# A change to a kernel

A Trainium2 kernel in Tile for eight cores. Each change is traced through the code before it is run; then its result is given, and at the end why.

## The reference

~~~python
import numpy as np
import jax
import jax.numpy as jnp
def _softmax(x, axis=-1):
    return jax.nn.softmax(x, axis=axis)
def _gelu(x):
    return jax.nn.gelu(x, approximate=True)
def _silu(x):
    return jax.nn.silu(x)
def _sigmoid(x):
    return jax.nn.sigmoid(x)
def _layernorm(x, axis=-1, eps=1e-05):
    m = jnp.mean(x, axis=axis, keepdims=True)
    v = jnp.var(x, axis=axis, keepdims=True)
    return (x - m) / jnp.sqrt(v + eps)
def _scatter_add(tgt, idx, src, axis=0):
    return tgt.at[idx].add(src)
def _segment_sum(src, seg, n):
    return jax.ops.segment_sum(src, seg, n)
kernel_name = 'mk_macaron_d1_jaxref_r8_8a8c38'
def setup_float32(seed: int=0):
    np.random.seed(seed)
    _w = jnp.asarray
    def _L0_attn_setup():
        import jax, jax.numpy as jnp
        import numpy as np
        import math
        D_MODEL = 512
        N_HEADS = 32
        HEAD_DIM = D_MODEL // N_HEADS
        CLIP_QKV = 8.0
        ALIBI_BIAS_MAX = 8
        LN_EPS = 1e-05
        def _alibi_slopes(total_num_heads: int, alibi_bias_max: int) -> jnp.ndarray:
            next_p2 = 2 ** math.ceil(math.log2(total_num_heads))
            m = jnp.arange(1, next_p2 + 1, dtype=jnp.float32) * (alibi_bias_max / next_p2)
            slopes = 1.0 / jnp.power(2.0, m)
            if next_p2 != total_num_heads:
                slopes = jnp.concatenate([slopes[1::2], slopes[::2]])[:total_num_heads]
            return slopes
        def _layer_norm(x, w, b):
            mu = jnp.mean(x, axis=-1, keepdims=True)
            var = jnp.var(x, axis=-1, keepdims=True)
            return (x - mu) * jax.lax.rsqrt(var + LN_EPS) * w + b
        key = jax.random.key(0)
        k0, k1, k2 = jax.random.split(key, 3)
        B, S = (2, 256)
        return {'hidden_states': jax.random.normal(k0, (B, S, D_MODEL), dtype=jnp.float32), 'w_qkv': jax.random.normal(k1, (3 * D_MODEL, D_MODEL), dtype=jnp.float32) * 0.02, 'q_ln_w': jnp.ones((D_MODEL,), jnp.float32), 'q_ln_b': jnp.zeros((D_MODEL,), jnp.float32), 'k_ln_w': jnp.ones((D_MODEL,), jnp.float32), 'k_ln_b': jnp.zeros((D_MODEL,), jnp.float32), 'w_out': jax.random.normal(k2, (D_MODEL, D_MODEL), dtype=jnp.float32) * 0.02}
    _L0_attn_in = _L0_attn_setup()
    def _L0_ffn_setup():
        import jax, jax.numpy as jnp
        import numpy as np
        D_MODEL = 512
        D_FF = 1376
        key = jax.random.key(0)
        k1, k2, k3, k4 = jax.random.split(key, 4)
        x = jax.random.normal(k1, (2, 256, D_MODEL), dtype=jnp.float32)
        W_gate = jax.random.normal(k2, (D_FF, D_MODEL), dtype=jnp.float32) * D_MODEL ** (-0.5)
        W_up = jax.random.normal(k3, (D_FF, D_MODEL), dtype=jnp.float32) * D_MODEL ** (-0.5)
        W_down = jax.random.normal(k4, (D_MODEL, D_FF), dtype=jnp.float32) * D_FF ** (-0.5)
        return {'x': x, 'W_gate': W_gate, 'W_up': W_up, 'W_down': W_down}
    _L0_ffn_in = _L0_ffn_setup()
    _d = {'L0_attn_hidden_states': _L0_attn_in['hidden_states'], 'L0_attn_w_qkv': _L0_attn_in['w_qkv'], 'L0_attn_q_ln_w': _L0_attn_in['q_ln_w'], 'L0_attn_q_ln_b': _L0_attn_in['q_ln_b'], 'L0_attn_k_ln_w': _L0_attn_in['k_ln_w'], 'L0_attn_k_ln_b': _L0_attn_in['k_ln_b'], 'L0_attn_w_out': _L0_attn_in['w_out'], 'L0_ffn_W_gate': _L0_ffn_in['W_gate'], 'L0_ffn_W_up': _L0_ffn_in['W_up'], 'L0_ffn_W_down': _L0_ffn_in['W_down']}
    _x0 = _d['L0_attn_hidden_states']
    _d['L0_attn_hidden_states'] = jax.random.normal(jax.random.fold_in(jax.random.key(0), 1), (1, 1024, 512), dtype=_x0.dtype)
    del _x0
    return _d
def reference_float32(L0_attn_hidden_states, L0_attn_w_qkv, L0_attn_q_ln_w, L0_attn_q_ln_b, L0_attn_k_ln_w, L0_attn_k_ln_b, L0_attn_w_out, L0_ffn_W_gate, L0_ffn_W_up, L0_ffn_W_down):
    def _L0_attn_ref(hidden_states, w_qkv, q_ln_w, q_ln_b, k_ln_w, k_ln_b, w_out):
        import jax, jax.numpy as jnp
        import numpy as np
        import math
        D_MODEL = 512
        N_HEADS = 32
        HEAD_DIM = D_MODEL // N_HEADS
        CLIP_QKV = 8.0
        ALIBI_BIAS_MAX = 8
        LN_EPS = 1e-05
        def _alibi_slopes(total_num_heads: int, alibi_bias_max: int) -> jnp.ndarray:
            next_p2 = 2 ** math.ceil(math.log2(total_num_heads))
            m = jnp.arange(1, next_p2 + 1, dtype=jnp.float32) * (alibi_bias_max / next_p2)
            slopes = 1.0 / jnp.power(2.0, m)
            if next_p2 != total_num_heads:
                slopes = jnp.concatenate([slopes[1::2], slopes[::2]])[:total_num_heads]
            return slopes
        def _layer_norm(x, w, b):
            mu = jnp.mean(x, axis=-1, keepdims=True)
            var = jnp.var(x, axis=-1, keepdims=True)
            return (x - mu) * jax.lax.rsqrt(var + LN_EPS) * w + b
        B, S, D = hidden_states.shape
        qkv = jnp.einsum('bsd,ed->bse', hidden_states, w_qkv)
        qkv = jnp.clip(qkv, -CLIP_QKV, CLIP_QKV)
        q, k, v = jnp.split(qkv, 3, axis=-1)
        q = _layer_norm(q, q_ln_w, q_ln_b)
        k = _layer_norm(k, k_ln_w, k_ln_b)
        q = q.reshape(B, S, N_HEADS, HEAD_DIM)
        k = k.reshape(B, S, N_HEADS, HEAD_DIM)
        v = v.reshape(B, S, N_HEADS, HEAD_DIM)
        scale = HEAD_DIM ** (-0.5)
        scores = jnp.einsum('bqhd,bkhd->bhqk', q, k) * scale
        pos = jnp.arange(S)
        rel = pos[None, :] - pos[:, None]
        slopes = _alibi_slopes(N_HEADS, ALIBI_BIAS_MAX)
        bias = slopes[:, None, None] * rel.astype(jnp.float32)
        causal = rel <= 0
        scores = jnp.where(causal[None, None], scores + bias[None], -jnp.inf)
        probs = jax.nn.softmax(scores, axis=-1)
        attn = jnp.einsum('bhqk,bkhd->bqhd', probs, v).reshape(B, S, D)
        return jnp.einsum('bsd,ed->bse', attn, w_out)
    def _L0_ffn_ref(x, W_gate, W_up, W_down):
        import jax, jax.numpy as jnp
        import numpy as np
        D_MODEL = 512
        D_FF = 1376
        out_shape = x.shape[:-1] + (W_down.shape[0],)
        xf = x.reshape(-1, x.shape[-1])
        up = jnp.einsum('td,fd->tf', xf, W_up)
        gate = jax.nn.silu(jnp.einsum('td,fd->tf', xf, W_gate))
        h = gate * up
        y = jnp.einsum('tf,df->td', h, W_down)
        return y.reshape(out_shape)
    x = L0_attn_hidden_states
    x = x + 0.5 * _L0_ffn_ref(_layernorm(x, axis=-1), L0_ffn_W_gate, L0_ffn_W_up, L0_ffn_W_down)
    x = x + _L0_attn_ref(_layernorm(x, axis=-1), L0_attn_w_qkv, L0_attn_q_ln_w, L0_attn_q_ln_b, L0_attn_k_ln_w, L0_attn_k_ln_b, L0_attn_w_out)
    x = x + 0.5 * _L0_ffn_ref(_layernorm(x, axis=-1), L0_ffn_W_gate, L0_ffn_W_up, L0_ffn_W_down)
    return x
_drawn_inputs = setup_float32
def setup_float32(seed=0):
    import zlib
    import numpy as np
    out = dict(_drawn_inputs(seed))
    spreads = {'L0_attn_q_ln_w': (1.0, 0.6),
     'L0_attn_q_ln_b': (0.0, 0.8),
     'L0_attn_k_ln_w': (1.0, 0.6),
     'L0_attn_k_ln_b': (0.0, 0.8)}
    factors = {}
    for name, (base, spread) in spreads.items():
        noise = np.random.default_rng([zlib.crc32(name.encode()), seed]).standard_normal(out[name].shape)
        drawn = base * np.exp(spread * noise) if base else spread * noise
        out[name] = jnp.asarray(drawn.astype(out[name].dtype))
    for name, factor in factors.items():
        out[name] = (out[name] * factor).astype(out[name].dtype)
    return out
def setup_inputs():
    return {k: jnp.asarray(v).astype(jnp.bfloat16) for k, v in setup_float32(0).items()}
def reference(**inputs):
    out = reference_float32(**{k: v.astype(jnp.float32) for k, v in inputs.items()})
    return jax.tree.map(lambda v: v.astype(jnp.bfloat16), out)
~~~

## The kernel

This version passes the check below.

~~~python
import numpy as np
import ml_dtypes
from concourse import mybir
import concourse.bass as bass
from concourse.libnrt import PhysicalAddress, get_dma_mask_from_physical, logical_to_physical_core_id
from concourse.kernels.custom_comms.mesh import tile_mesh_alltoall_device
G = [list(range(8))]
MESH = ("core_a", "core_b", "hbm")
BF = mybir.dt.bfloat16
F32 = mybir.dt.float32
AF = mybir.ActivationFunctionType
AX = mybir.AxisListType
OP = mybir.AluOpType
EPS = 1e-5
NEG = -1.0e30
NT = 11
FSTART = [128 * i for i in range(8)] + [992, 1120, 1248]
def input_shard_spec():
    return {
        "L0_attn_hidden_states": (None, MESH, None),
        "L0_attn_q_ln_w": (MESH,),
        "L0_attn_q_ln_b": (MESH,),
        "L0_attn_k_ln_w": (MESH,),
        "L0_attn_k_ln_b": (MESH,),
    }
def _consts():
    bf = ml_dtypes.bfloat16
    pos = np.arange(1024)
    krows = np.stack([pos // 128 * 128, pos // 128 * 128, pos % 128, pos % 128]).astype(np.float32)
    slopes = np.zeros((8, 4, 4), np.float32)
    for core in range(8):
        for h in range(4):
            sl = np.float32(2.0 ** (-(core * 4 + h + 1) / 4.0))
            hi = np.float32(bf(sl))
            slopes[core, :, h] = [hi, np.float32(bf(sl - hi))] * 2
    return krows.astype(bf), slopes
def units_of(i):
    return [(0, 1), (2, 3)] if i < 4 else [(0,), (1,), (2,), (3,)]
def groups_of(i):
    if i == 4:
        return [((0, 1), "pe"), ((2,), "pe"), ((3,), "pe")]
    return [((0, 1), "dma"), ((2, 3), "dma")]
def attention_order(tiles=(3, 2, 7, 1, 6, 5, 4)):
    S1 = [("s1", (t, u)) for t in tiles for u in range(len(units_of(t)))]
    order, late = [], []
    pe = dve = act = dma = 0.0
    slots, bfree = [0.0] * 3, [0.0] * 2
    prep_done = (5.0, 0.6, 4.0, 2.6)
    left = {g: sum(len(groups_of(t)) for t in tiles if t // 2 == g) for g in range(4)}
    opened = set()
    SEM = 0.12
    while S1 or late:
        cand = []
        if S1:
            cand.append((max(pe, slots[0], prep_done[S1[0][1][0] // 2]), 0, S1[0]))
        if late:
            r, nm, ar = late[0]
            if nm == "ptr":
                r = max(r, slots[0])
            elif ar[0] // 2 not in opened:
                r = max(r, bfree[0])
            cand.append((max(pe, r), 1, (nm, ar)))
        st, _, (nm, ar) = min(cand)
        order.append((nm, ar))
        t, u = ar
        n = 128 * (t + 1)
        w = n + 128 if t == 1 else n
        if nm == "s1":
            S1.pop(0)
            heads = units_of(t)[u]
            pe = st + (len(heads) * (w + 128)) / 1400.0 + 0.05
            slots.pop(0)
            dve = max(dve, pe + SEM) + 0.065 + len(heads) * w * 0.00104
            act = max(act, dve + SEM) + len(heads) * (0.16 + w * 0.000833)
            slots.append(act + SEM)
            slots.sort()
            for g, (hs, how) in enumerate(groups_of(t)):
                if hs[-1] == heads[-1]:
                    if how == "pe":
                        late.append((act + SEM - 0.3, "ptr", (t, g)))
                    else:
                        dma = max(dma + 0.35, act + 1.5) + len(hs) * w * 0.000875
                        late.append((dma + 1.2, "pv", (t, g)))
        elif nm == "ptr":
            late.pop(0)
            cols = len(groups_of(t)[u][0]) * w
            pe = st + cols * 0.00052
            pool = slots
            pool.pop(0)
            dve = max(dve, pe + SEM) + 0.065 + cols * 0.00052
            pool.append(dve + SEM)
            pool.sort()
            late.append((dve + SEM, "pv", ar))
        else:
            late.pop(0)
            pe = st + 0.03 * len(groups_of(t)[u][0]) * (w // 128)
            if t // 2 not in opened:
                opened.add(t // 2)
                bfree.pop(0)
            left[t // 2] -= 1
            if left[t // 2] == 0:
                order.append(("fin", (t // 2,)))
                dve = max(dve, pe + SEM) + 0.45
                bfree.append(dve + SEM)
                bfree.sort()
        late.sort()
    return order
def kernel(tc, ins, outs):
    nc = tc.nc
    x_in = ins["L0_attn_hidden_states"]
    wg, wu, wd = ins["L0_ffn_W_gate"], ins["L0_ffn_W_up"], ins["L0_ffn_W_down"]
    wqkv, wo = ins["L0_attn_w_qkv"], ins["L0_attn_w_out"]
    lnv = [ins["L0_attn_q_ln_w"], ins["L0_attn_q_ln_b"], ins["L0_attn_k_ln_w"], ins["L0_attn_k_ln_b"]]
    out = outs[0]
    krows_np, slopes_np = _consts()
    krows_d = nc.inline_tensor(krows_np, name="krows_table")
    slopes_d = nc.inline_tensor(slopes_np, name="slopes_table")
    pid = nc.gpsimd.partition_id()
    with tc.sbuf_pool(name="w", bufs=1) as wp, tc.sbuf_pool(name="t", bufs=2) as tp, \
            tc.psum_pool(name="ps", bufs=1) as pp, \
            tc.manual_schedule(engines={mybir.EngineType.PE, mybir.EngineType.Activation, mybir.EngineType.DVE}):
        def psA(name):
            return pp.tile([128, 2, 512], F32, name=name, tag="A", bufs=3)
        def psB(name, dt=F32, n=512):
            return pp.tile([128, n], dt, name=name, tag="B", bufs=2)
        x = wp.tile([128, 512], BF, name="x")
        nc.sync.dma_start(out=x[:], in_=x_in[0])
        nc.scalar.preload_act_table(AF.Sqrt)
        ident_t = wp.tile([128, 128], BF, name="ident_t")
        mask_t = wp.tile([128, 128], BF, name="mask_t")
        ident, mask_qk = ident_t[:], mask_t[:]
        fw = ((0, 1376),)
        wgT = [wp.tile([128, 4, n], BF, name=f"wgT{i}") for i, (_, n) in enumerate(fw)]
        wuT = [wp.tile([128, 4, n], BF, name=f"wuT{i}") for i, (_, n) in enumerate(fw)]
        wdT = [wp.tile([128, n, 512], BF, name=f"wdT{i}") for i, n in enumerate((4, 4, 3))]
        wqT = [wp.tile([128, 4, 512], BF, name=f"wqT{i}") for i in range(3)]
        woT = wp.tile([128, 4, 512], BF, name="woT")
        wraw = wp.tile([128, NT, 512], BF, name="wraw")
        WG = ((0, 4, 0), (4, 4, 512), (8, 3, 992))
        for f0, nf, lo in WG:
            nc.sync.dma_start(out=wraw[:, f0:f0 + nf, :], in_=wg[lo:lo + 128 * nf, :].rearrange("(a p) d -> p a d", p=128))
        nc.sync.dma_start_transpose(out=wuT[0][:], in_=wu[:, :])
        for i, (lo, hi) in enumerate(((0, 512), (512, 1024), (992, 1376))):
            nc.sync.dma_start_transpose(out=wdT[i][:], in_=wd[:, lo:hi])
        for i in range(3):
            nc.sync.dma_start_transpose(out=wqT[i][:], in_=wqkv[512 * i:512 * i + 512, :])
        eps = wp.tile([128, 1], F32, name="eps")
        nc.gpsimd.memset(eps[:], EPS)
        c8, c16 = wp.tile([128, 1], F32, name="c8"), wp.tile([128, 1], F32, name="c16")
        nc.gpsimd.memset(c8[:], 8.0)
        nc.gpsimd.memset(c16[:], 16.0)
        eps4 = wp.tile([128, 1], F32, name="eps4")
        nc.gpsimd.memset(eps4[:], 4.0 * EPS)
        identf = wp.tile([128, 128], F32, name="identf")
        ident2 = wp.tile([128, 128], BF, name="ident2")
        zero = wp.tile([128, 128], F32, name="zero")
        nc.gpsimd.memset(zero[:], 0.0)
        for dst, fill, op in ((ident_t, 1.0, OP.not_equal), (ident2, 2.0, OP.not_equal), (mask_t, NEG, OP.is_ge),
                              (identf, 1.0, OP.not_equal)):
            nc.gpsimd.affine_select(out=dst[:], in_=zero[:], pattern=[[-1, 128]], compare_op=op, fill=fill, base=0,
                                    channel_multiplier=1)
        fin = [wp.tile([128, 8, 256], BF, name=f"fin{c}") for c in range(2)]
        vaug = wp.tile([128, 8, 4, 17], BF, name="vaug")
        nc.gpsimd.memset(vaug[:], 1.0)
        qz = wp.tile([128, 4, 8, 128], BF, name="qz")
        def warm(n, rhs=None):
            ps = psB("warm")
            for _ in range(n):
                nc.tensor.matmul(ps[:], lhsT=ident, rhs=wgT[0][:, 0, 0:512] if rhs is None else rhs, start=True, stop=True)
        def wt_mm(g, c):
            f0, nf, _ = WG[g]
            ps = pp.tile([128, 2, 2, 512], BF, name=f"wt{g}{c}", tag="A", bufs=3)
            for d in range(2):
                for f in range(nf):
                    nc.tensor.transpose(ps[:, 0, d, 128 * f:128 * f + 128],
                                        wraw[:, f0 + f, 256 * c + 128 * d:256 * c + 128 * d + 128], ident)
            return ps
        def wt_evac(ps, g, c):
            _, nf, lo = WG[g]
            dst, src = wgT[0][:, 2 * c:2 * c + 2, lo:lo + 128 * nf], ps[:, 0, :, 0:128 * nf]
            if c == 0:
                nc.vector.tensor_copy(dst, src)
            else:
                nc.scalar.copy(dst, src)
        def stat_tiles(tag, parts):
            return (tp.tile([128, parts, 6], F32, name=f"st_{tag}", tag="st"),
                    tp.tile([128, 2], F32, name=f"mv_{tag}", tag=f"mv_{tag}"),
                    tp.tile([128, 1], F32, name=f"sd_{tag}", tag="sd"),
                    tp.tile([128, 1], F32, name=f"rs_{tag}", tag=f"rs_{tag}"))
        def rstd(t, e):
            st, mv, sd, rs = t
            nc.vector.bn_aggr(mv[:], st[:])
            nc.scalar.activation(sd[:], mv[:, 1:2], AF.Sqrt, bias=e[:])
            nc.vector.reciprocal(rs[:], sd[:])
            return mv, rs
        def normalize(dst, src, mv, rs):
            nc.vector.tensor_scalar(out=dst, in0=src, scalar1=mv[:, 0:1], scalar2=rs[:],
                                    op0=OP.subtract, op1=OP.mult)
        def transposed(src, tag, make=None):
            dst = tp.tile([128, 4, 128], BF, name=f"xT_{tag}", tag="xT")
            for c in range(2):
                if make is not None:
                    make(c)
                ps = psB(f"tr_{tag}{c}", BF, 1024)
                for d in (2 * c, 2 * c + 1):
                    nc.tensor.transpose(ps[:, 128 * (d % 2):128 * (d % 2) + 128], src[:, 128 * d:128 * d + 128], ident)
                o = dst[:, 2 * c:2 * c + 2, :].rearrange("p a b -> p (a b)")
                nc.vector.tensor_copy(o, ps[:, 0:256])
            return dst
        def ln_t(src, t, tag, e):
            mv, rs = rstd(t, e)
            xn = tp.tile([128, 512], BF, name=f"xn_{tag}", tag="xn")
            nb = tp.tile([128, 1], F32, name=f"nbl_{tag}", tag="nbl")
            nc.vector.scalar_tensor_tensor(out=nb[:], in0=mv[:, 0:1], scalar=-1.0, in1=rs[:], op0=OP.mult, op1=OP.mult)
            normalize(xn[:, 0:256], src[0], mv, rs)
            nc.scalar.activation(xn[:, 256:512], src[1], AF.Identity, scale=rs[:], bias=nb[:])
            def make(c):
                pass
            return transposed(xn, tag, make)
        def gate_up(xT, tag, fill=0):
            hT = wp.tile([128, NT, 128], BF, name=f"hT_{tag}", tag="hT")
            groups = ((0, 4), (4, 4), (8, 3))
            ps = [None] * 3
            def mm(g, wi):
                f0, nf = groups[g]
                for fi in range(nf):
                    w = (wgT, wuT)[wi][0]
                    c0 = FSTART[f0 + fi]
                    for d in range(4):
                        nc.tensor.matmul(ps[g][:, wi, 128 * fi:128 * fi + 128], lhsT=w[:, d, c0:c0 + 128],
                                         rhs=xT[:, d, :], start=(d == 0), stop=(d == 3))
            def act(g):
                f0, nf = groups[g]
                n = 128 * nf
                sg = tp.tile([128, 512], BF, name=f"sg_{tag}{g}", tag="sg")
                nc.scalar.activation(sg[:, 0:n], ps[g][:, 0, 0:n], AF.Silu)
                nc.vector.tensor_tensor(out=hT[:, f0:f0 + nf, :].rearrange("p a b -> p (a b)"), in0=sg[:, 0:n],
                                        in1=ps[g][:, 1, 0:n], op=OP.mult)
            for g in range(3):
                ps[g] = psA(f"gu_{tag}{g}")
            if tag == "a":
                mm(0, 0), mm(1, 0), mm(2, 0)
                warm(8)
                for g in range(3):
                    mm(g, 1), act(g)
            else:
                for g in range(3):
                    mm(g, 0), mm(g, 1), act(g)
            return hT
        def down_mm(y, hT, c, f, **kw):
            k = 96 if f == 7 else 128
            nc.tensor.matmul(y[:, 0:256], lhsT=hT[0:k, f, :], rhs=wdT[f // 4][0:k, f % 4, 256 * c:256 * c + 256], **kw)
        def down(hT, ys, fs):
            for c, y in enumerate(ys):
                if fs[0] == 0:
                    nc.tensor.matmul(y[:, 0:256], lhsT=ident2[:], rhs=x[:, 256 * c:256 * c + 256], start=True, stop=False)
                for f in fs:
                    down_mm(y, hT, c, f, start=False, stop=(f == 10))
        def residual(dst, y, resid, c, st=None):
            nc.vector.scalar_tensor_tensor(out=dst[:, 256 * c:256 * c + 256], in0=y[:, 0:256], scalar=0.5,
                                           in1=resid[:, 256 * c:256 * c + 256], op0=OP.mult, op1=OP.add)
            if st is not None:
                nc.vector.bn_stats(st[:, c, :], dst[:, 256 * c:256 * c + 256])
        kT = wp.tile([128, 1024], BF, name="kT")
        nc.gpsimd.memset(kT[64:128, :], 0.0)
        nc.gpsimd.dma_start(out=kT[64:68, :], in_=krows_d[:, :])
        slopes = wp.tile([128, 4], F32, name="slopes")
        nc.gpsimd.dma_start(out=slopes[64:68, :], in_=slopes_d[bass.ds(pid, 1)].rearrange("o p h -> (o p) h"))
        wb4 = wp.tile([4, 64], BF, name="wb4")
        for i in range(4):
            nc.gpsimd.dma_start(out=wb4[i:i + 1, :], in_=lnv[i][:].unsqueeze(0))
        nc.gpsimd.tensor_scalar(out=wb4[0:2, :], in0=wb4[0:2, :], scalar1=0.25, scalar2=None, op0=OP.mult)
        hm = wp.tile([64, 4], F32, name="hm")
        nc.gpsimd.memset(hm[:], 1.0)
        for base, cm, step in ((0, 1, -16), (15, -1, 16)):
            nc.gpsimd.affine_select(out=hm[:], in_=hm[:], pattern=[[step, 4]], compare_op=OP.is_ge, fill=0.0, base=base,
                                    channel_multiplier=cm)
        x1 = wp.tile([128, 512], F32, name="x1")
        ta = stat_tiles("a", 1)
        nc.vector.bn_stats(ta[0][:, 0, :], x[:])
        warm(5, x[:])
        w0 = wt_mm(0, 0)
        xTa = ln_t([x[:, 0:256], x[:, 256:512]], ta, "a", eps)
        nc.scalar.preload_act_table(AF.Silu)
        wt_evac(w0, 0, 0)
        for g, c in ((0, 1), (1, 0), (1, 1), (2, 0), (2, 1)):
            wt_evac(wt_mm(g, c), g, c)
        nc.vector.memset(qz[:], 0.0)
        for h in range(4):
            nc.gpsimd.tensor_scalar(out=qz[64:68, h, :, :].rearrange("p a b -> p (a b)"), in0=kT[64:68, :], scalar1=0.0,
                                    scalar2=slopes[64:68, h:h + 1], op0=OP.mult, op1=OP.add)
        hT = gate_up(xTa, "a")
        nc.scalar.preload_act_table(AF.Sqrt)
        ys = [psA(f"y_a{c}")[:, 0, :] for c in range(2)]
        for fs in ((0, 1, 2, 3), (4, 5, 6, 7), (8, 9, 10)):
            down(hT, ys, fs)
        tb = stat_tiles("b", 2)
        for c in range(2):
            nc.vector.bn_stats(tb[0][:, c, :], ys[c][:, 0:256])
        warm(6)
        xT2 = ln_t([y[:, 0:256] for y in ys], tb, "b", eps4)
        for c in range(2):
            nc.scalar.activation(x1[:, 256 * c:256 * c + 256], ys[c][:, 0:256], AF.Copy, scale=0.5)
        send = wp.tile([128, 8, 2, 64], BF, name="send")
        sendv = wp.tile([128, 8, 64], BF, name="sendv")
        recv = wp.tile([128, 8, 2, 64], BF, name="recv")
        recvv = wp.tile([128, 8, 64], BF, name="recvv")
        cls, stt, psq = [], [], []
        for i in range(3):
            psq.append(pp.tile([128, 2, 512], F32, name=f"qkv{i}", tag="A", bufs=3))
            for d in range(4):
                nc.tensor.matmul(psq[i][:, 0, :], lhsT=xT2[:, d, :], rhs=wqT[i][:, d, :], start=(d == 0), stop=(d == 3))
        warm(8)
        wbp = psB("wbp", BF, 1024)
        nc.tensor.transpose(wbp[0:64, 0:4], wb4[:], ident[0:4, 0:4])
        warm(6)
        def clip(dst, src):
            nc.vector.tensor_scalar(out=dst, in0=src, scalar1=8.0, scalar2=-8.0, op0=OP.min, op1=OP.max)
        def finish(i):
            st, mv, sd, rs = stt[i]
            sg = -1.0 if i == 0 else 1.0
            nc.vector.reciprocal(rs[:], sd[:])
            nb = tp.tile([128, 1], F32, name=f"nb{i}", tag="nb")
            nc.vector.scalar_tensor_tensor(out=nb[:], in0=mv[:, 0:1], scalar=sg, in1=rs[:], op0=OP.mult, op1=OP.mult)
            m = 8 if i == 0 else 4
            if i == 1:
                nr = tp.tile([128, 1], F32, name="nr", tag="nr")
                nc.vector.tensor_scalar(out=nr[:], in0=rs[:], scalar1=-1.0, scalar2=None, op0=OP.mult)
                rs = nr
            nc.scalar.activation(send[:, 0:m, i, :], cls[i][:, 0:64 * m].rearrange("p (s c) -> p s c", c=64), AF.Identity,
                                 scale=rs[:], bias=nb[:])
            if m < 8:
                nc.vector.tensor_scalar(out=send[:, m:8, i, :], in0=cls[i][:, 64 * m:512].rearrange("p (s c) -> p s c", c=64),
                                        scalar1=rs[:], scalar2=nb[:], op0=OP.mult, op1=OP.add)
        for i in range(2):
            cls.append(tp.tile([128, 512], F32, name=f"cl{i}", tag=f"cl{i}", bufs=1))
            stt.append(stat_tiles(f"qk{i}", 1))
        rk = wp.tile([128, 512], F32, name="rk")
        clip(cls[0][:], psq[0][:, 0, :])
        nc.scalar.activation(rk[:], psq[1][:, 0, :], AF.Relu, bias=c8[:])
        for i in range(2):
            nc.vector.bn_stats(stt[i][0][:, 0, :], cls[i][:])
            nc.vector.bn_aggr(stt[i][1][:], stt[i][0][:])
            nc.scalar.activation(stt[i][2][:], stt[i][1][:, 1:2], AF.Sqrt, bias=eps[:])
            if i == 0:
                nc.scalar.activation(cls[1][:], rk[:], AF.Relu, scale=-1.0, bias=c16[:])
            finish(i)
        clip(sendv[:], psq[2][:, 0, :].rearrange("p (s c) -> p s c", s=8))
        nc.scalar.preload_act_table(AF.Exp)
        wbc = wp.tile([64, 4], F32, name="wbc")
        nc.scalar.copy(wbc[:], wbp[0:64, 0:4])
        wqh = wp.tile([64, 2, 4], F32, name="wqh")
        for a in range(2):
            nc.gpsimd.tensor_scalar(out=wqh[:, a, :], in0=hm[:], scalar1=wbc[:, a:a + 1], scalar2=None, op0=OP.mult)
        with tc.collective(replica_groups=G, shared_outs=[recv[:], recvv[:]], sems=2) as cc:
            s0, s1_ = cc.sems
            i0 = cc.remote_dma_broadcast_einops(recv[:].rearrange("p r c f -> p r (c f)"),
                                                send[:].rearrange("p r c f -> p r (c f)"), remote_sem=s0,
                                                rearrange="R p S f -> S p R f")
            i1 = cc.remote_dma_broadcast_einops(recvv[:], sendv[:], remote_sem=s1_, rearrange="R p S f -> S p R f")
            cc.wait_inc(s0, i0, acquire=[recv[:]])
            cc.wait_inc(s1_, i1, acquire=[recvv[:]])
        nc.sync.dma_start_transpose(out=woT[:], in_=wo[:, :])
        qt = wp.tile([64, 8, 128], BF, name="qt")
        psg = []
        for g in range(2):
            psk = pp.tile([128, 2048], BF, name=f"psk{g}", tag="A", bufs=3)
            psq = psB(f"psq{g}", BF, 1024)
            psg.append(psq)
            for c, ps in ((0, psq), (1, psk)):
                for r in range(4):
                    nc.tensor.transpose(ps[0:64, 128 * r:128 * r + 128], recv[:, 4 * g + r, c, :], ident)
            nc.scalar.activation(kT[0:64, 512 * g:512 * g + 512], psk[0:64, 0:512], AF.Identity, scale=wbc[:, 2:3],
                                 bias=wbc[:, 3:4])
        def flat(t):
            return t.rearrange("p a b -> p (a b)")
        def expand(eng, r2, src):
            for h in range(4):
                eng.tensor_scalar(out=flat(qz[0:64, h, 2 * r2:2 * r2 + 2, :]), in0=src, scalar1=wqh[:, 0, h:h + 1],
                                  scalar2=wqh[:, 1, h:h + 1], op0=OP.mult, op1=OP.add)
        expand(nc.vector, 1, psg[0][0:64, 256:512])
        nc.scalar.copy(flat(qt[:, 4:8, :]), psg[1][0:64, 0:512])
        nc.vector.tensor_copy(flat(qt[:, 0:2, :]), psg[0][0:64, 0:256])
        expand(nc.gpsimd, 3, flat(qt[:, 6:8, :]))
        expand(nc.gpsimd, 0, flat(qt[:, 0:2, :]))
        nc.gpsimd.tensor_copy(vaug[:, :, :, 0:16], recvv[:].rearrange("p r (h d) -> p r h d", h=4))
        expand(nc.gpsimd, 2, flat(qt[:, 4:6, :]))
        att = wp.tile([128, 8, 64], BF, name="att")
        negm, os_, probs, pts = {}, {}, {}, {}
        def s1(i, u):
            heads = units_of(i)[u]
            ps = psA(f"s1_{i}_{u}")
            subs = [(1, ps[:, 0, :].rearrange("p (h c) -> p h c", h=2)), (0, ps[:, 1, 0:256].rearrange("p (h c) -> p h c", h=2))] \
                if i == 1 else [(i, ps[:] if i < 4 else ps[:].rearrange("p a b -> p (a b)").unsqueeze(1))]
            for t, sc in subs:
                n = 128 * (t + 1)
                for hh, h in enumerate(heads):
                    for k0 in range(0, n, 512):
                        k1 = min(n, k0 + 512)
                        nc.tensor.matmul(sc[:, hh, k0:k1], lhsT=qz[:, h, t, :], rhs=kT[:, k0:k1], start=True, stop=k1 < n)
                    nc.tensor.matmul(sc[:, hh, n - 128:n], lhsT=ident, rhs=mask_qk, start=False, stop=True)
            gi = [g for g, (hs, _) in enumerate(groups_of(i)) if heads[-1] in hs][0]
            ghs, how = groups_of(i)[gi]
            if heads[0] == ghs[0]:
                probs[(i, gi)] = tp.tile([128, 2048], BF, name=f"p{i}_{gi}", tag="p", bufs=4)
                pts[(i, gi)] = tp.tile([128, 2048], BF, name=f"pt{i}_{gi}", tag="pt", bufs=6)
            p = probs[(i, gi)]
            for t, sc in subs:
                if u == 0:
                    negm[t] = tp.tile([128, 4], F32, name=f"negm{t}", tag="negm", bufs=3)
                nc.vector.tensor_reduce(negm[t][:, heads[0]:heads[-1] + 1], sc[:, :, 0:128 * (t + 1)], axis=AX.X, op=OP.max,
                                        negate=True)
            for t, sc in subs:
                n = 128 * (t + 1)
                for hh, h in enumerate(heads):
                    o = ghs.index(h) * n + (512 if (i, t) == (1, 0) else 0)
                    nc.scalar.activation(p[:, o:o + n], sc[:, hh, 0:n], AF.Exp, bias=negm[t][:, h:h + 1])
            if how == "dma" and heads[-1] == ghs[-1]:
                m = 768 if i == 1 else len(ghs) * 128 * (i + 1)
                nc.sync.dma_start_transpose(out=pts[(i, gi)][:, 0:m].rearrange("p (b q) -> p b q", q=128), in_=p[:, 0:m])
        def ptr(i, gi):
            m = len(groups_of(i)[gi][0]) * 128 * (i + 1)
            ps = pp.tile([128, 2048], BF, name=f"pt{i}_{gi}_ps", tag="A", bufs=3)
            for b in range(m // 128):
                nc.tensor.transpose(ps[:, 128 * b:128 * b + 128], probs[(i, gi)][:, 128 * b:128 * b + 128], ident)
            nc.vector.tensor_copy(pts[(i, gi)][:, 0:m], ps[:, 0:m])
            if gi == 0 and 2 in os_:
                for _ in range(4):
                    nc.tensor.matmul(os_[2][:, 256:512], lhsT=ident, rhs=kT[:, 0:256], start=True, stop=True)
        def pv(i, gi):
            if i // 2 not in os_:
                os_[i // 2] = psB(f"o{i // 2}")
            pt = pts[(i, gi)]
            b = 0
            for t in (1, 0) if i == 1 else (i,):
                for h in groups_of(i)[gi][0]:
                    c = 68 * (t % 2) + 17 * h
                    for j in range(t + 1):
                        nc.tensor.matmul(os_[i // 2][:, c:c + 17], lhsT=pt[:, 128 * b:128 * b + 128],
                                         rhs=vaug[:, j, h, :], start=(j == 0), stop=(j == t))
                        b += 1
        def fin_o(g):
            ov = os_[g][:, 0:136].rearrange("p (t a) -> p t a", t=8)
            ri = tp.tile([128, 8], F32, name=f"ri{g}", tag="ri")
            nc.vector.reciprocal(ri[:], ov[:, :, 16])
            nc.vector.tensor_tensor(out=att[:, 2 * g:2 * g + 2, :].rearrange("p t (h d) -> p (t h) d", h=4), in0=ov[:, :, 0:16],
                                    in1=ri[:].unsqueeze(2).to_broadcast([128, 8, 16]), op=OP.mult)
        for name, args in attention_order():
            {"s1": s1, "ptr": ptr, "pv": pv, "fin": fin_o}[name](*args)
        nc.scalar.preload_act_table(AF.Sqrt)
        yos = [psA(f"yo{c}")[:, 0, :] for c in range(2)]
        for c in range(2):
            nc.tensor.matmul(yos[c][:, 0:256], lhsT=identf[:], rhs=x1[:, 256 * c:256 * c + 256], start=True, stop=False)
        arec = wp.tile([128, 8, 64], BF, name="arec")
        tile_mesh_alltoall_device(tc, arec[:], att[:], "R p S f -> S p R f", replica_groups=G)
        aT = transposed(arec[:].rearrange("p r f -> p (r f)"), "o")
        x2 = wp.tile([128, 512], F32, name="x2")
        tcs = stat_tiles("c", 2)
        for c in range(2):
            cs = slice(256 * c, 256 * c + 256)
            for d in range(4):
                nc.tensor.matmul(yos[c][:, 0:256], lhsT=aT[:, d, :], rhs=woT[:, d, cs], start=False, stop=(d == 3))
            nc.vector.bn_stats(tcs[0][:, c, :], yos[c][:, 0:256])
        warm(4)
        xTc = ln_t([y[:, 0:256] for y in yos], tcs, "c", eps)
        for c in range(2):
            nc.scalar.copy(x2[:, 256 * c:256 * c + 256], yos[c][:, 0:256])
        nc.scalar.preload_act_table(AF.Silu)
        hT = gate_up(xTc, "c")
        x3 = [wp.tile([128, 256], BF, name=f"x3_{c}") for c in range(2)]
        y = [psB(f"y_c{c}") for c in range(2)]
        for c, fs in ((0, range(8)), (1, range(2)), (0, range(8, 11)), (1, range(2, 11))):
            for f in fs:
                down_mm(y[c], hT, c, f, start=(f == 0), stop=(f == 10))
            if fs[-1] == 10:
                nc.vector.scalar_tensor_tensor(out=x3[c][:], in0=y[c][:, 0:256], scalar=0.5,
                                               in1=x2[:, 256 * c:256 * c + 256], op0=OP.mult, op1=OP.add)
        with tc.collective(replica_groups=G, shared_outs=[f_[:] for f_ in fin], sems=2) as cc:
            for arm in tc.SwitchCoreId([mybir.EngineType.Pool, mybir.EngineType.SP], n=512):
                node, rank = arm.node_id_4, arm.logical % 8
                first = arm.logical - rank
                phys = [logical_to_physical_core_id(first + r, node) for r in range(8)]
                pa = PhysicalAddress.from_phys(phys[0], node_id=node)
                masks = [get_dma_mask_from_physical(p, phys[0]) for p in phys]
                for c in range(2):
                    cc.remote_dma(fin[c][:, rank, :], x3[c][:], remote_sem=cc.sems[c], pid=pa.pnc, routing_id=pa.rid,
                                  dma_engine_mask=masks[rank])
                for c in range(2) if rank == 0 else ():
                    cc.wait_inc(cc.sems[c], sum(bin(m).count("1") for m in masks), acquire=[fin[c][:]])
                    nc.sync.dma_start(out=out[0].rearrange("(r p) d -> p r d", p=128)[:, :, 256 * c:256 * c + 256],
                                      in_=fin[c][:])
~~~

## The check

Each version is built for the chip and then run in the instruction-level simulator with its race detector on. The run must end, and the outputs must be finite and agree with the reference within bounds. A version can fail by a data race, a semaphore race, a deadlock, NaN or inf, wrong values, a read of memory that it has not written, or a refusal by the build. The simulator fills memory that was never written with NaN and refuses most reads of bytes that still belong to an earlier tile. Tile gives a tile its slot at its first write; tiles of one tag take their slots in the order in which the code first writes them, while other ready work may be reordered; a deadlock over slots is found when the kernel is built.

## Change 1, to the kernel above

~~~diff
--- before.py
+++ after.py
@@ -138,7 +138,7 @@
         wraw = wp.tile([128, NT, 512], BF, name="wraw")
         WG = ((0, 4, 0), (4, 4, 512), (8, 3, 992))
         for f0, nf, lo in WG:
-            nc.sync.dma_start(out=wraw[:, f0:f0 + nf, :], in_=wg[lo:lo + 128 * nf, :].rearrange("(a p) d -> p a d", p=128))
+            nc.sync.dma_start(out=wraw[:, f0:f0 + nf, :], in_=wg[lo:lo + 128 * nf, :].rearrange("(p a) d -> p a d", p=128))
         nc.sync.dma_start_transpose(out=wuT[0][:], in_=wu[:, :])
         for i, (lo, hi) in enumerate(((0, 512), (512, 1024), (992, 1376))):
             nc.sync.dma_start_transpose(out=wdT[i][:], in_=wd[:, lo:hi])
~~~

### Trace

1. The diff has one hunk, in the loop `for f0, nf, lo in WG`. The DRAM-side view of `wg[lo:lo + 128 * nf, :]` goes from `"(a p) d -> p a d"` to `"(p a) d -> p a d"`, with p=128. It touches the contents of `wraw[:, f0:f0 + nf, :]`. No pool tag, PSUM bank, semaphore or tile shape is named in it.

2. Shapes and bounds. For the groups (0,4,0), (4,4,512), (8,3,992) the slices are rows 0..511, 512..1023 and 992..1375. The row counts 512, 512 and 384 are all divisible by 128, giving a = 4, 4, 3. The view is [128, nf, 512] before and after, equal to `wraw[:, f0:f0 + nf, :]`. The last row is 992 + 383 = 1375, inside 1376. Does the new view break a DMA rule? The partition-side operand is unchanged SBUF, with dim 0 as partitions; the DRAM side has step nf*512 for p, 512 for a and 1 for d, with a contiguous last dim. The a and d dims even merge into one run of nf*512 elements. Dtype is bf16 on both sides, so no cast. The access is legal, and every byte of `wraw` is still written.

3. Which row lands where. Before: `wraw[p, f0 + a, :]` = wg row lo + 128*a + p. After: wg row lo + nf*p + a. First group: p=0,a=0 gives row 0 both ways; p=1,a=0 gives row 1 before and row 4 after; p=127,a=3 gives row 511 both ways. Middle group: p=64,a=1 gives 512+128+64=704 before and 512+256+1=769 after. Last group, nf=3: p=1,a=0 gives 993 before and 995 after; p=127,a=2 gives 1375 both ways.

4. Does the reader undo this permutation? `wt_mm` transposes `wraw[:, f0 + f, 256 * c + 128 * d:...]` into `ps[:, 0, d, 128 * f:128 * f + 128]`, so column 128*f + p of ps holds the row stored at `wraw[p, f0 + f]`. `wt_evac` copies `ps[:, 0, :, 0:128 * nf]` to `wgT[0][:, 2 * c:2 * c + 2, lo:lo + 128 * nf]` in plain column order. Thus wgT column lo + 128*f + p now holds gate row lo + nf*p + f. For lo=0, column 1 holds gate row 4, column 128 holds gate row 1. Nothing in either helper permutes back.

5. Could a consistent reordering of the hidden features cancel it? That needs `wuT` and `wdT` permuted the same way. `nc.sync.dma_start_transpose(out=wuT[0][:], in_=wu[:, :])` keeps natural rows, and `wdT` comes from `wd[:, lo:hi]`, also natural. In `gate_up`, `c0 = FSTART[f0 + fi]` and both `(wgT, wuT)[wi][0]` are read at `w[:, d, c0:c0 + 128]`. For fi=0, output partition 1 has the gate of feature 4 and the up of feature 1; `act` multiplies `sg` with `ps[g][:, 1, 0:n]` elementwise. So h pairs silu(gate 4) with up 1, and wdT weights it as feature 1. The permutation does not cancel.

6. Overlap at columns 992..1023: groups 1 and 2 both write them, group 2 later through `wt_evac(wt_mm(2, c), 2, c)`. Previously both wrote the same values. Now group 1's column 992 (f=3, p=96) holds row 512+384+3=899, and group 2's holds row 992. Is the order fixed? For each c the engine is the same (`nc.vector` for c=0, `nc.scalar` for c=1), and the Trainium skill gives these engines strict FIFO queues; Tile also tracks the write-after-write. Group 2 wins, with no race. `FSTART[7]` = 896 reads 896..1023, and `down_mm` uses k=96 for f=7, so columns 992..1023 of that block are dropped and feature coverage stays 1376.

7. How large is the error? Fixed rows of the permutation in the 512 groups satisfy 128*a + p = 4*p + a, so 127*a = 3*p, which holds only at p=0,a=0 and p=127,a=3 (3*p = 127 or 254 has no integer solution). Nearly all features are mispaired. Gate rows are independent random draws, so each FFN's output is essentially unrelated to the reference. It enters as x + 0.5*FFN in both the first and third block, since `gate_up(xTc, "c")` reads the same `wgT`. The contribution is of order tenths per element on x of order one, far above bf16 rounding.

8. Finiteness: every gate value is still a dot product of a real weight row with a normalized row; Silu is finite, layer norms keep eps, softmax keeps `negm`. `warm` reads `wgT` only into scratch banks. No NaN arises.

9. Weighing: shapes, bounds, dependencies and slots hold. The single fault is certain on every schedule: gate rows are permuted inside each group while up and down rows are not. The forecast is a run that ends with finite outputs that disagree with the reference.

Verdict before the run: it gives wrong values (chance of passing: 2 in 100).

### Result

The version gave wrong values.

~~~text
AssertionError: relative error 8.366582e-01 > 2e-2
assert 0.8366582434166886 < 0.02
~~~

## Trying a fix

Steps 4 and 5 found it: the relative error 8.366582e-01 against 2e-2 is the gate/up mispairing. One repair puts rows back in natural columns; `wt_evac` is a place for it that keeps the new load and leaves `wuT` and `wdT` alone.

~~~diff
--- before.py
+++ after.py
@@ -178,5 +178,6 @@
         def wt_evac(ps, g, c):
             _, nf, lo = WG[g]
-            dst, src = wgT[0][:, 2 * c:2 * c + 2, lo:lo + 128 * nf], ps[:, 0, :, 0:128 * nf]
+            dst = wgT[0][:, 2 * c:2 * c + 2, lo:lo + 128 * nf].rearrange("q d (p a) -> q d p a", a=nf)
+            src = ps[:, 0, :, 0:128 * nf].rearrange("q d (a p) -> q d p a", a=nf)
             if c == 0:
                 nc.vector.tensor_copy(dst, src)
~~~

PSUM column 128*a + p holds gate row lo + nf*p + a, and the copy now writes it to column lo + nf*p + a. Groups 1 and 2 again agree on columns 992 to 1023. Byte ranges, banks and instruction count stay. The new risk is the shape: VectorE and ScalarE now copy [128, 2, 128, nf], three free dims with a strided PSUM read, which the build could refuse. That seems unlikely. Chance of passing: 92 in 100.

The patched version passed the check.

The run confirms that unpermuting in `wt_evac` cures the fault and that VectorE and ScalarE take the [128, 2, 128, nf] copies, though the patched version was not run on a chip. The new load stays whole and no order is added. What is given up is the copy's unit-step PSUM read: neighbouring elements of the innermost dim now lie 128 columns apart.

## Why change 1 failed

The deciding rule comes from the code: `wgT`, `wuT` and `wdT` must share one feature order, because `act` multiplies gate and up elementwise and `down_mm` weights the product by the same index. Before the change `"(a p) d -> p a d"` kept it, matching the plain column order of `wt_mm` and `wt_evac`. A chip would be harmed too: the access is legal, and the gate rows would land in the same wrong columns there.

The trace in hindsight. The forecast was right. Steps 3 to 5 decided it.

Step 7's "of order tenths per element on x of order one" holds: each FFN's gate and up projections have about unit variance, so silu(gate)*up has rms about 0.6, and with `W_down` scaled by `D_FF ** (-0.5)` the halved term is about 0.3. The check's figure is a relative error of the final output, a different quantity, and how it builds up through attention was not run separately.

Step 6 is false at "feature coverage stays 1376" as far as gate rows go. The hidden columns still number 1376, but the group 1 columns 992..1023 that are overwritten held rows 899, 903, ..., 1023. The 24 of those rows below 992 are therefore never used, and 24 rows of 992..1023 are used twice. This adds to the same fault and does not change the verdict. In the patched version both groups write the same rows to those columns again, so the coverage is whole.

To carry over. When a rearrange in a weight load swaps which axis is outer, map a few rows through to the consumer and check that every operand paired by feature index uses the same order.
